# A change to a kernel

A Trainium2 kernel in raw Bass for eight cores. Each change is traced through the code before it is run; then its result is given, and at the end why.

## The inputs

From the reference program:

~~~python
kernel_name = 'mk_conv_preact_d1_conv_nchw192_9b1ea6'
_drawn_inputs = setup_inputs
def setup_inputs(seed: int = 0):
    np.random.seed(seed)
    _w = jnp.asarray
    def _rec_inputs():
        import jax
        import jax.numpy as jnp
        _gk = jax.random.key(seed)
        x = -0.0002221 + 1 * jax.random.normal(jax.random.fold_in(_gk, 1), (2, 192, 256, 256), jnp.float32)
        return x
    x = _rec_inputs()
    def _L0_conv_setup():
        import jax, jax.numpy as jnp
        import numpy as np
        DIM = 192
        HEADS = 8
        EPS = 1e-12
        def _l2norm(t):
            n = jnp.sqrt(jnp.sum(t * t, axis=-1, keepdims=True))
            return t / jnp.maximum(n, EPS)
        key = jax.random.key(seed)
        k1, k2, k3, k4 = jax.random.split(key, 4)
        b, c, h, w = (2, DIM, 256, 256)
        x = jax.random.normal(k1, (b, c, h, w), dtype=jnp.float32)
        qkv_w = jax.random.normal(k2, (3 * c, c), dtype=jnp.float32) * (1.0 / np.sqrt(c))
        dw_w = jax.random.normal(k3, (3 * c, 1, 3, 3), dtype=jnp.float32) * (1.0 / 3.0)
        proj_w = jax.random.normal(k4, (c, c), dtype=jnp.float32) * (1.0 / np.sqrt(c))
        temperature = jnp.ones((HEADS, 1, 1), dtype=jnp.float32)
        return {'x': x, 'qkv_w': qkv_w, 'dw_w': dw_w, 'proj_w': proj_w, 'temperature': temperature}
    _L0_conv_all = _L0_conv_setup()
    _L0_conv_in = {k: v for k, v in _L0_conv_all.items() if k in ('qkv_w', 'dw_w', 'proj_w', 'temperature', )}
    del _L0_conv_all
    return {
        "x": x,
        "L0_conv_qkv_w": _L0_conv_in["qkv_w"],
        "L0_conv_dw_w": _L0_conv_in["dw_w"],
        "L0_conv_proj_w": _L0_conv_in["proj_w"],
        "L0_conv_temperature": _L0_conv_in["temperature"],
    }
def setup_inputs(seed=0):
    import zlib
    import numpy as np
    out = dict(_drawn_inputs(seed))
    spreads = {'L0_conv_temperature': (1.0, 0.2)}
    factors = {}
    for name, (base, spread) in spreads.items():
        noise = np.random.default_rng([zlib.crc32(name.encode()), seed]).standard_normal(out[name].shape)
        drawn = base * np.exp(spread * noise) if base else spread * noise
        out[name] = jnp.asarray(drawn.astype(out[name].dtype))
    for name, factor in factors.items():
        out[name] = (out[name] * factor).astype(out[name].dtype)
    return out
~~~

## The kernel

This version passes the check below. Parts that the changes do not touch are left out, as marked.

~~~python
from contextlib import ExitStack
import numpy as np
from concourse import mybir
ALU = mybir.AluOpType
ACT = mybir.ActivationFunctionType
F32 = mybir.dt.float32
AX_X = mybir.AxisListType.X
CORES = 8
P = 128
BATCH, C, H, W = 2, 192, 256, 256
HEADS, HC = 8, 24
CHUNKS = 8
ROWS1 = H // CHUNKS
ROW_GROUPS, CHUNK_GROUPS = 2, 2
ROWS2 = ROWS1 // ROW_GROUPS
OWN = CHUNKS // CHUNK_GROUPS
REST = C - P
SETS1, SETS2 = ROWS1 + 2, ROWS2 + 2
PAD = W + 2
LQ, LK = HC * OWN, HC * CHUNKS
GROUP = 32
MAIN_HEADS = P // GROUP
EXTRA = GROUP - HC
OUT_COLS = W + W // 2
LATE_HEADS = [6, 7, 4, 5]
HALF_HEADS = {"rest": [6, 7, 6, 7], "extra": [4, 5, 4, 5]}
GROUPS = 32
GN_EPS, NORM_EPS = 1e-5, 1e-12
BN = 512
GN_ROWS = 16
GN_CHUNK = GN_ROWS * W
GN_PER_PARTITION = C * H // P
GN_PARTS = [(r, GN_ROWS) for r in range(0, GN_PER_PARTITION, GN_ROWS)][:-1] + [
    (GN_PER_PARTITION - 16, 8), (GN_PER_PARTITION - 8, 4), (GN_PER_PARTITION - 4, 4)]
FOLD_AFTER = 17
FOLDED = 6 * sum(n for _, n in GN_PARTS[:FOLD_AFTER]) * W // BN - 3
X_SLOTS = CHUNKS + CHUNKS // 2
GN_RING = 4
BANK = 512
DMA = 16
TAPS = [(dy, dx) for dy in range(3) for dx in range(3)]
LAST = len(TAPS) - 1
CHUNK_HALVES, ROW_PAIRS = "own chunks, others", "even rows, odd rows"
TILES = {"k0": (8, C, None), "q0": (4, 0, None), "k_rest": (4, C + P, CHUNK_HALVES), "q_rest": (4, P, ROW_PAIRS),
         "v0": (8, 2 * C, None), "v_rest": (4, 2 * C + P, CHUNK_HALVES)}
NAMES = list(TILES)
SLOTS = {name: n for name, (n, _, _) in TILES.items()}
STAGE1, STAGE2 = NAMES[:4], NAMES[4:]
FIRST_SLOT = {name: sum(SLOTS[m] for m in NAMES[:i]) for i, name in enumerate(NAMES)}
ALL_SLOTS = sum(SLOTS.values())
QK_SLOTS = sum(SLOTS[m] for m in STAGE1)
USED_BY = {"k0": "v0", "q0": "v_rest"}
RING_OF = {v: k for k, v in USED_BY.items()} | {m: m for m in STAGE1}
DVE_TILES = ["k0", "q0", "k_rest"]
PRODUCTS = {m: 3 if m == "k0" else 2 for m in DVE_TILES + STAGE2}
def products(m, r):
    return 0 if r == 0 else min(2, PRODUCTS[m]) if r == 1 else PRODUCTS[m]
def tap_count(m, r, k):
    return sum(len(TAPS) - products(m, n) for n in range(r)) + k - products(m, r) + 1
def half_taps(m, half, k):
    return tap_count(m, ROWS2 - 1, k) + half * (len(TAPS) - products(m, ROWS2 - 1))
def made(m, r, n):
    return sum(products(m, i) for i in range(r)) + n + 1
def added(m, r, n):
    return sum(products(m, i) - 1 for i in range(r) if products(m, i)) + n
U_RING = {"k0": 4, "q0": 4, "k_rest": 4, "q_rest": 2}
def u_schedule():
    def fills(g):
        tiles = STAGE2 if g >= SETS1 else ["q_rest"] + DVE_TILES if g % 2 else DVE_TILES
        return [(g, m, j) for m in tiles for j in range(SLOTS[m] // 2)]
    first1 = fills(0) + fills(1) + fills(2)
    steps1 = [fills(r + 3) for r in range(ROWS1)]
    steps1[-1] += fills(SETS1 + 1)
    steps2 = [fills(SETS1 + r + 3) if r + 3 < SETS2 else [] for r in range(ROWS2 + 1)]
    steps2[0] = fills(SETS1 + 2) + steps2[0]
    return first1, steps1, steps2
def fill_groups(r, fills):
    return [fills[2 * n:2 * n + 2] for n in range(4)] + [fills[8:]]
def small_fill_schedule():
    order = []
    for r in range(ROWS1):
        order += [(m, r, j) for m in ("k0", "q0") for j in range(SLOTS[m] // 2)]
        if r % 2 == 0:
            order += [("q_rest", r, j) for j in range(2)]
        order += [("k_rest", r, j) for j in range(2)]
        if r == 1:
            order += [("bias", 0, 0)]
    return order
def late_schedule():
    order = [("attn", 0, j) for j in range(4)]
    for n in range(ROWS2):
        order += [(what, n, j) for what in ("attended", "projected") for j in range(4)]
    return order
FIRST_BANKS = [0, 1, 6, 7]
WARM_UP = 7
CAUGHT_UP = ROWS2 - 1
LAST_ROW = ROWS2 - 1
LATE_BANKS = 6
def attended_in(r):
    if r < 2:
        return []
    return [r - 2] if r < CAUGHT_UP else [r - 2, r - 1] if r == CAUGHT_UP else [r - 1]
def parted(r, fills):
    return [fills] if r == 2 else [fills[n:n + 2] for n in range(0, len(fills), 2)]
def conv_preact_core(nc, x_img, x_k, x_v, x_own, w_qkv_t, taps_in, proj_in, temperature, ident_in, group_avg_in, group_sel_in,
                     edge_mask_in, out):
    first_fills1, step_fills1, step_fills2 = u_schedule()
    u_order = first_fills1 + sum(step_fills1, []) + sum(step_fills2, [])
    u_index = {f: n for n, f in enumerate(u_order)}
    u_banks = [FIRST_BANKS[n % len(FIRST_BANKS)] if n < len(first_fills1) else n % 2 for n in range(len(u_order))]
    small_index = {f: n for n, f in enumerate(small_fill_schedule())}
    late_index = {f: n for n, f in enumerate(late_schedule())}
    def u_count(g, tile):
        return u_index[g, tile, SLOTS[tile] // 2 - 1] + 1
    def set_count(g):
        return max(n for f, n in u_index.items() if f[0] == g or f[:2] == (g + 1, "q_rest")) + 1
    def first_set(tile):
        return 0 if tile in STAGE1 else SETS1
    k_norms = nc.dram_tensor("k_norms", [C, CHUNKS], F32).ap()
    q_norms = nc.dram_tensor("q_norms", [C, OWN], F32).ap()
    with ExitStack() as ctx:
        nc.disable_value_cache = True
        ctx.enter_context(nc.allow_non_contiguous_dma("norms of a few KB are permuted"))
        def sb(name, shape, dt=F32):
            return ctx.enter_context(nc.sbuf_tensor(name, shape, dt))
        def sem(name):
            return ctx.enter_context(nc.semaphore(name))
        w_main, w_rest = sb("w_main", [P, 3 * C]), sb("w_rest", [P, 3 * C])
        taps = sb("taps", [P, len(TILES), 9])
# ... lines 130 to 142 left out
        x_ring = sb("x_ring", [P, 2, X_SLOTS, W])
        u_mem = sb("u_mem", [P, sum(U_RING[m] * SLOTS[m] for m in STAGE1) * PAD])
        conv_mem = sb("conv_mem", [P, 36, W])
        group_avg = conv_mem[:, 34, 0:P]
# ... lines 147 to 152 left out
        product_mem = sb("product_mem", [P, 16, W])
        u_start = {m: PAD * sum(U_RING[n] * SLOTS[n] for n in STAGE1[:i]) for i, m in enumerate(STAGE1)}
        u = {m: u_mem[:, u_start[o]:u_start[o] + U_RING[o] * SLOTS[m] * PAD].rearrange("p (q s w) -> p q s w", q=U_RING[o], w=PAD)
             for m, o in RING_OF.items()}
        def two(first, n):
            return [conv_mem[:, first:first + n], conv_mem[:, first + n:first + 2 * n]]
# ... lines 159 to 166 left out
        def conv_of(m, r):
            if m in STAGE1:
                return conv[m][r % 3]
            return conv[m][(r - 1) % 4] if r else conv[RING_OF[m]][(ROWS1 + r) % 3]
# ... lines 171 to 175 left out
        k_scale = u_mem[0:LQ, u_start["q_rest"]:u_start["q_rest"] + HEADS * LK].rearrange("p (h n) -> p h n", h=HEADS)
        at = u_mem[:, u_start["q_rest"]:u_start["q_rest"] + 2 * CHUNKS * P].rearrange("p (s n) -> p s n", n=P)
        at_main = at[:, 0:CHUNKS]
        at_half = {"rest": at[:, CHUNKS:CHUNKS + OWN], "extra": at[:, CHUNKS + OWN:]}
# ... lines 180 to 183 left out
        psum = ctx.enter_context(nc.psum_tensor("psum", [P, 8, BANK], F32))
        def small_bank(f):
            return psum[:, 2 + small_index[f] % 2, :]
        def late_bank(f):
            if f[:2] == ("projected", LAST_ROW) and f[2] >= 2:
                return psum[:, f[2] - 2, :]
            return psum[:, 2 + late_index[f] % LATE_BANKS, :]
# ... lines 191 to 196 left out
        u_ready, u_evac = sem("u_ready"), sem("u_evac")
# ... lines 198 to 214 left out
        CONSTS, LATE_CONSTS, EXTRA_COPIES = 6, 3, 12
        squares = [(m, r, part) for r in range(ROWS1) for m in STAGE1 if m != "q_rest" or r % 2 == 0 for part in range(SLOTS[m] // 4)]
        squared_at = {square: n + 1 for n, square in enumerate(squares)}
        def used(engine, m, r):
            engine.wait_ge(small_ready, small_index[m, r, SLOTS[m] // 2 - 1 if m != "q_rest" else 1] + 1)
            engine.wait_ge(squared, squared_at[m, r, SLOTS[m] // 4 - 1])
        block = ctx.enter_context(nc.Block())
        @block.sync
        def _(sp):
            x_gn = x_img.rearrange("c h w -> (c h) w").rearrange("(p r) w -> p r w", p=P)
            def gn_load(k):
                r, n = GN_PARTS[k]
                sp.dma_start(gn_in[k % GN_RING][:, 0:n * W], x_gn[:, r:r + n, :]).then_inc(gn_loaded[k % GN_RING], DMA)
            def load_set(g):
                if g >= 2:
                    sp.wait_ge(u_ready, set_count(g - 2))
                source, t = (x_k, g) if g < SETS1 else (x_v, g - SETS1)
                sp.dma_start(x_ring[:, g % 2, :, :], source[:, t, :, :]).then_inc(x_loaded[g % 2], DMA)
# ... lines 233 to 246 left out
            def copy_input(r):
                sp.dma_start(out[:, r], x_own[:, r]).then_inc(input_copied, DMA)
# ... lines 249 to 252 left out
            def load_proj():
                sp.wait_ge(taps_done["k_rest"], tap_count("k_rest", ROWS1 - 1, LAST))
                sp.dma_start(proj, proj_in).then_inc(proj_loaded, DMA)
            v0_extra = [((GROUP * j + HC, OWN * half), REST * half + (EXTRA * j if j < 3 else GROUP)) for half in range(2) for j in range(4)]
            v_rest_extra = [((REST * half + GROUP * j + HC, 0), REST * half + GROUP + EXTRA * (j + 1)) for half in range(2) for j in range(2)]
            def copy_extra(r, tile, sources, copied, px=slice(0, W)):
                for rows, to in sources:
                    sp.dma_start(v_extra[r % 2][to:to + EXTRA, :, px],
                                 conv_of(tile, r)[rows[0]:rows[0] + EXTRA, rows[1]:rows[1] + OWN, px]).then_inc(copied, DMA)
            def gather_extra(r):
                if r >= 2:
                    sp.wait_ge(attended_made, 4 * (r - 1))
                sp.wait_ge(taps_done["v0"], tap_count("v0", r, LAST))
                copy_extra(r, "v0", v0_extra, extra_copied[r % 2])
                sp.wait_ge(taps_done["v_rest"], tap_count("v_rest", r, LAST))
                copy_extra(r, "v_rest", v_rest_extra, extra_copied[r % 2])
            def gather_last():
                sp.wait_ge(attended_made, 4 * (LAST_ROW - 1))
                for e, copied in enumerate((extra_copied[LAST_ROW % 2], last_copied)):
                    sp.wait_ge(taps_done["v0"], half_taps("v0", e, LAST))
                    copy_extra(LAST_ROW, "v0", v0_extra, copied, slice(P * e, P * (e + 1)))
                    sp.wait_ge(taps_done["v_rest"], half_taps("v_rest", e, LAST))
                    copy_extra(LAST_ROW, "v_rest", v_rest_extra, copied, slice(P * e, P * (e + 1)))
            def store_norms():
                sp.wait_ge(norms_ready, 1)
                inv = nrm[:, 3]
                at = FIRST_SLOT
                sp.dma_start(k_norms[0:P, :], inv[:, at["k0"]:at["k0"] + CHUNKS]).then_inc(norms_stored, DMA)
                for half in range(2):
                    sp.dma_start(k_norms[P:C, OWN * half:OWN * (half + 1)],
                                 inv[REST * half:REST * (half + 1), at["k_rest"]:at["k_rest"] + CHUNKS // 2]).then_inc(norms_stored, DMA)
                sp.dma_start(q_norms[0:P, :], inv[:, at["q0"]:at["q0"] + OWN]).then_inc(norms_stored, DMA)
                for n in range(2):
                    sp.dma_start(q_norms[P:C, 2 * n:2 * n + 2],
                                 inv[REST * n:REST * (n + 1), at["q_rest"]:at["q_rest"] + 2]).then_inc(norms_stored, DMA)
                sp.wait_ge(norms_stored, 6 * DMA)
                sp.dma_start(row_scale[:, :], q_norms.rearrange("(h c) s -> (c s) h", h=HEADS)).then_inc(scales_loaded, DMA)
# ... lines 290 to 292 left out
            load_proj()
            for r in range(ROWS2 + 1):
                if r - 1 == LAST_ROW:
                    gather_last()
                elif r:
                    gather_extra(r - 1)
                if r + 4 < SETS2:
# ... lines 300 to 302 left out
            for q in range(2):
                sp.wait_ge(out_stored[q], DMA * ROWS2 // 2)
        @block.gpsimd
        def _(pool):
            def add_product(m, r, n):
                pool.wait_ge(product_made[m], made(m, r, n))
                pool.dma_start(conv_of(m, r), product_of[m], accum_op=ALU.add).then_inc(product_added[m], DMA)
            def add_products(tiles, r):
                for n in range(1, max(PRODUCTS[m] for m in tiles)):
                    for m in tiles:
                        if n < products(m, r):
                            add_product(m, r, n)
            def add_out(r):
                pool.wait_ge(late_evac, late_index["projected", r, 3] + (5 if r == LAST_ROW else 1))
                if r == 0:
                    pool.wait_ge(input_copied, DMA * ROWS2)
                pool.dma_start(out[:, r], result[:, r % 2], accum_op=ALU.add).then_inc(out_stored[r % 2], DMA)
            for r in range(1, ROWS1):
                add_products(DVE_TILES, r)
            add_products(STAGE2, 1)
            for r in range(ROWS2 + 1):
                if r + 2 < ROWS2:
                    add_products(STAGE2, r + 2)
                if r == 1:
                    pool.wait_ge(logits_ready, 1)
                    pool.memset(at, 0.0).then_inc(at_zeroed, 1)
                    pool.memset(logits_mem[0:LQ, HEADS * LK:], 0.0).then_inc(at_zeroed, 1)
                for n in attended_in(r):
                    add_out(n)
        @block.tensor
        def _(pe):
            pe.wait_ge(consts_loaded, CONSTS * DMA)
            pe.wait_ge(gn_dve, 1)
            pe.matmul(psum[:, 0, 0:2], group_avg[:, :], gn[:, 0:2], start=True, stop=True).then_inc(gn_pe, 1)
            pe.wait_ge(gn_dve, 2)
            pe.matmul(psum[:, 1, 0:2], group_sel[:, 0, :], gn[:, 4:6], start=True, stop=True)
            pe.matmul(psum[:, 1, 2:4], group_sel[:, 1, :], gn[:, 4:6], start=True, stop=True).then_inc(gn_pe, 1)
            for n in range(WARM_UP):
                pe.matmul(psum[:, 7, 0:W], group_avg[:, :], conv_mem[:, 35, :], start=n == 0, stop=n + 1 == WARM_UP)
            pe.wait_ge(gn_dve, 4)
            pe.wait_ge(weights_scaled, 2)
            def biases(tiles, bank, at=0):
                for i, m in enumerate(tiles, at):
                    n, col, halves = TILES[m]
                    rows, parts = (REST, 2) if halves else (P, 1)
                    for half in range(parts):
                        bias = bank[rows * half:rows * (half + 1), i:i + 1]
                        pe.matmul(bias, w_main[:, col:col + rows], gn_shift[:, 0:1], start=True, stop=False)
                        mm = pe.matmul(bias, w_rest[0:REST, col:col + rows], gn_shift[0:REST, 1:2], start=False, stop=True)
                return mm
            biases(STAGE1[:1], psum[:, 2, :]).then_inc(gn_pe, 1)
            seen, pairs, filled = set(), {}, {}
            def first_conv(fills):
                for pair in (fills[n:n + 2] for n in range(0, len(fills), 2)):
                    last = []
                    for g, m, j in pair:
                        f = u_index[g, m, j]
                        if g not in seen:
                            seen.add(g)
                            pe.wait_ge(x_loaded[g % 2], DMA * (g // 2 + 1))
                        before = [n for n in range(f) if u_banks[n] == u_banks[f]]
                        if before:
                            pe.wait_ge(u_evac, before[-1] + 1)
                        n, col, halves = TILES[m]
                        bank = psum[:, u_banks[f], :]
                        s = 4 * (j // 2) + j % 2
                        parts = [(bank, P, s, g)]
                        if halves == CHUNK_HALVES:
                            parts = [(bank[REST * half:REST * (half + 1)], REST, OWN * half + s, g) for half in range(2)]
                        elif halves == ROW_PAIRS:
                            parts = [(bank[REST * half:REST * (half + 1)], REST, s, g - 1 + half) for half in range(2)]
                        for to, width, s, x_set in parts:
                            pe.matmul(to, w_main[:, col:col + width], x_ring[:, x_set % 2, s:s + 3:2, :], start=True, stop=False)
                        last.append((parts, col))
                    for parts, col in last:
                        for to, width, s, x_set in parts:
                            rows, slot = slice(REST * (s % 2), REST * (s % 2 + 1)), CHUNKS + s // 2
                            mm = pe.matmul(to, w_rest[rows, col:col + width], x_ring[rows, x_set % 2, slot:slot + 2, :],
                                           start=False, stop=True)
                        mm.then_inc(u_ready, 1)
            def free_small(f):
                if "small" in pairs:
                    pe.wait_ge(pair_evac, 2 * pairs.pop("small"))
                if small_index[f] >= 2:
                    pe.wait_ge(small_evac, small_index[f] - 1)
                filled["small"] = small_index[f] + 1
            def tap_tiles(r, crossing, ahead, dy, start=False, stop=False):
                for dx in range(3):
                    for half in range(2):
                        bank, over = (3 - half, 1 - half) if crossing else (2 + half, ahead)
                        rows = slice(REST * half, REST * (half + 1))
                        for n in range(2):
                            mm = pe.matmul(psum[REST * n:REST * (n + 1), bank, :], diag[rows, 3 * dy + dx, :],
                                           u["q_rest"][rows, (r // 2 + over) % U_RING["q_rest"], 2 * n:2 * n + 2, dx:dx + W],
                                           start=start and dx == 0, stop=stop and dx == 2)
                return mm
            def convolve_row_pair(r, part):
                if part == 0:
                    if r == 0:
                        pe.wait_ge(diag_made, 1)
# ... lines 403 to 411 left out
            def convolved(m, r):
                if m in DVE_TILES:
                    pe.wait_ge(taps_done[m], tap_count(m, r, LAST))
                if m == "q_rest":
                    pe.wait_ge(pair_evac, 2 * (r // 2 + 1))
# ... lines 417 to 479 left out
            def free_late(f):
                if late_index[f] >= LATE_BANKS:
                    pe.wait_ge(late_evac, late_index[f] - LATE_BANKS + 1)
            def transpose_attn():
                pe.wait_ge(attn_ready, 1)
                pe.wait_ge(at_zeroed, 2)
                by_slot = logits_mem[0:LQ, :].rearrange("p (n s) -> p s n", s=CHUNKS)
                for j in range(4):
                    bank = late_bank(("attn", 0, j))
                    for i in range(OWN):
                        for g in range(4):
                            if j < 2:
                                h, s = g, OWN * j + i
                            else:
                                h, s = HALF_HEADS["rest" if j == 2 else "extra"][g], OWN * (g // 2) + i
                            mm = pe.matmul(bank[GROUP * g:GROUP * (g + 1), LQ * i:LQ * (i + 1)], by_slot[:, s, HC * h:HC * h + GROUP],
                                           ident[0:LQ, 0:LQ], start=True, stop=True)
                            if i == OWN - 1:
                                mm.then_inc(attn_transposed, 1)
            def attend_main(n):
                v0 = conv_of("v0", n)
                pe.wait_ge(taps_done["v0"], tap_count("v0", n, LAST))
                if n == 0:
                    pe.wait_ge(late_evac, 4)
                for s in range(CHUNKS):
                    for j in range(4):
                        f, rows = ("attended", n, j), slice(GROUP * j, GROUP * j + HC)
                        if s == 0:
                            free_late(f)
                        pe.matmul(late_bank(f)[:, 0:W], at_main[rows, s, :], v0[rows, s, :], start=s == 0, stop=s == CHUNKS - 1)
            def attend_half(n, phase):
                data = {"rest": conv_of("v_rest", n), "extra": v_extra[n % 2]}
                if phase == 0:
                    pe.wait_ge(taps_done["v_rest"], tap_count("v_rest", n, LAST))
                    pe.wait_ge(extra_copied[n % 2], EXTRA_COPIES * DMA * (n // 2 + 1))
                else:
                    pe.wait_ge(half_attended, 4 * (n + 1))
                for s in range(OWN):
                    for j in range(4):
                        part = "rest" if (j < 2) == (phase == 0) else "extra"
                        to = j if phase == 0 else (j + 2) % 4
                        rows = slice(GROUP * j, GROUP * j + HC)
                        mm = pe.matmul(late_bank(("attended", n, to))[:, W:2 * W], at_half[part][rows, s, :], data[part][rows, s, :],
                                       start=phase == 0 and s == 0, stop=phase == 1 and s == OWN - 1)
                        if s == OWN - 1:
                            mm.then_inc(attended_made if phase else half_attended, 1)
            def project(n):
                if n == 0:
                    pe.wait_ge(proj_loaded, DMA)
                order = [(h, j, half) for j in range(4) for half, h in enumerate((j, LATE_HEADS[j]))]
                for i, (h, j, half) in enumerate(order):
                    if half == 0:
                        pe.wait_ge(late_evac, late_index["attended", n, j] + 1)
                    for s in range(OWN):
                        f, rows = ("projected", n, s), slice(GROUP * s, GROUP * s + HC)
                        if i == 0:
                            free_late(f)
                        mm = pe.matmul(late_bank(f)[:, 0:W], proj[rows, h, 0:P], attended[n % 2][rows, j, W * half:W * (half + 1)],
                                       start=i == 0, stop=i == HEADS - 1)
                        if i == HEADS - 1:
                            mm.then_inc(projected, 1)
                for i, (h, j, half) in enumerate(order):
                    for s in range(OWN):
                        f, rows = ("projected", n, s), slice(GROUP * s, GROUP * s + HC)
                        for e in range(2):
                            px = W * half + P * e
                            mm = pe.matmul(late_bank(f)[REST * e:REST * (e + 1), W:OUT_COLS], proj[rows, h, P:C],
                                           attended[n % 2][rows, j, px:px + P], start=i == 0, stop=i == HEADS - 1)
                            if i == HEADS - 1:
                                mm.then_inc(projected, 1)
            def attend_last(e):
                r, px, late = LAST_ROW, slice(P * e, P * (e + 1)), slice(W + P * e, W + P * (e + 1))
                v0, v_rest, extra = conv_of("v0", r), conv_of("v_rest", r), v_extra[r % 2]
                pe.wait_ge(taps_done["v0"], half_taps("v0", e, LAST))
                for s in range(CHUNKS):
                    for j in range(4):
                        f, rows = ("attended", r, j), slice(GROUP * j, GROUP * j + HC)
                        if s == 0 and e == 0:
                            free_late(f)
                        pe.matmul(late_bank(f)[:, px], at_main[rows, s, :], v0[rows, s, px], start=s == 0, stop=s == CHUNKS - 1)
                pe.wait_ge(taps_done["v_rest"], half_taps("v_rest", e, LAST))
                if e == 0:
                    pe.wait_ge(extra_copied[r % 2], EXTRA_COPIES * DMA * (r // 2 + 1))
                else:
                    pe.wait_ge(last_copied, EXTRA_COPIES * DMA)
                for phase in range(2):
                    if phase:
                        pe.wait_ge(half_attended, 4 * (r + 1 + e))
                    for s in range(OWN):
                        for j in range(4):
                            rest = (j < 2) == (phase == 0)
                            to = j if phase == 0 else (j + 2) % 4
                            rows = slice(GROUP * j, GROUP * j + HC)
                            mm = pe.matmul(late_bank(("attended", r, to))[:, late], at_half["rest" if rest else "extra"][rows, s, :],
                                           (v_rest if rest else extra)[rows, s, px], start=phase == 0 and s == 0, stop=phase == 1 and s == OWN - 1)
                            if s == OWN - 1:
                                mm.then_inc(attended_made if phase else half_attended, 1)
            def project_last(e):
                r = LAST_ROW
                order = [(h, j, half) for j in range(4) for half, h in enumerate((j, LATE_HEADS[j]))]
                if e == 0:
                    pe.wait_ge(u_evac, len(u_order))
                for i, (h, j, half) in enumerate(order):
                    if half == 0:
                        pe.wait_ge(late_evac, late_index["attended", r, j] + 1 + 4 * e)
                    px = slice(W * half + P * e, W * half + P * (e + 1))
                    for s in range(OWN):
                        f, rows = ("projected", r, s), slice(GROUP * s, GROUP * s + HC)
                        if i == 0 and e == 0 and s < 2:
                            free_late(f)
                        mm = pe.matmul(late_bank(f)[:, P * e:P * (e + 1)], proj[rows, h, 0:P], attended[r % 2][rows, j, px],
                                       start=i == 0, stop=i == HEADS - 1)
                        if i == HEADS - 1:
                            mm.then_inc(projected, 1)
                for i, (h, j, half) in enumerate(order):
                    px = slice(W * half + P * e, W * half + P * (e + 1))
                    for s in range(OWN):
                        f, rows = ("projected", r, s), slice(GROUP * s, GROUP * s + HC)
                        mm = pe.matmul(late_bank(f)[REST * e:REST * (e + 1), W:OUT_COLS], proj[rows, h, P:C], attended[r % 2][rows, j, px],
                                       start=i == 0, stop=i == HEADS - 1)
                        if i == HEADS - 1:
                            mm.then_inc(projected, 1)
            by_pixels(ROWS1 - 1, step_fills2[0])
            for r in range(1, ROWS2):
                parts = parted(r, step_fills2[r])
                first_conv(sum(parts[0:1], []))
                if r == 2:
                    transpose_attn()
                for i, n in enumerate(attended_in(r)):
                    attend_main(n)
                    attend_half(n, 0)
                    if i == 0:
                        first_conv(sum(parts[1:2], []))
                    attend_half(n, 1)
                    if i == 0:
                        first_conv(sum(parts[2:], []))
                    project(n)
                if not attended_in(r):
                    first_conv(sum(parts[1:], []))
            for e in range(2):
                attend_last(e)
                project_last(e)
        @block.scalar
        def _(act):
            def take_u(fills):
                for g, m, j in fills:
                    if g == SETS1 and j == 0:
                        act.wait_ge(bias_ready, 5)
                    if g == 0 and m == STAGE1[1] and j == 0:
                        act.wait_ge(bias_ready, 4)
                    f, t = u_index[g, m, j], g - first_set(m)
                    place = g % 4 if m != "q_rest" else g // 2 % 2
                    if j == 0 and g >= 4:
                        before = g - 4
                        if m == "q_rest":
                            act.wait_ge(pair_ready, (before - 1) // 2 + 1)
                        else:
                            tile, row, rows = (RING_OF[m], before, ROWS1) if before < SETS1 else (m, before - SETS1, ROWS2)
                            if row >= rows:
                                act.wait_ge(taps_done[tile], tap_count(tile, rows - 1, 5 if row == rows else LAST))
                            else:
                                if products(tile, row):
                                    act.wait_ge(product_made[tile], made(tile, row, products(tile, row) - 1))
                                row, k = (row - 1, 5) if products(tile, row) == 3 else (row, 2)
                                act.wait_ge(taps_done[tile], tap_count(tile, row, k))
                    act.wait_ge(u_ready, f + 1)
                    s0 = 4 * (j // 2) + j % 2
                    rows = u[m][:, place, s0:s0 + 3:2, 1:W + 1]
                    bank = psum[:, u_banks[f], :].rearrange("p (s w) -> p s w", s=2)
                    first = 1 if m == "q_rest" else 0
                    if t in (first, (SETS1 if m in STAGE1 else SETS2) - 1):
                        edge = 0 if t == first else 1
                        for s in range(2):
                            slot = FIRST_SLOT[m] + s0 + 2 * s
                            ins = act.activation(rows[:, s], bank[:, s], ACT.Identity, bias=edge_bias[:, edge, slot:slot + 1])
                    else:
                        i = NAMES.index(m)
                        ins = act.activation(rows, bank, ACT.Identity, bias=u_bias[:, i:i + 1])
                    ins.then_inc(u_evac, 1)
            def take_pixels(m, r, fills):
                for j in fills:
# ... lines 661 to 663 left out
                    if m == "k0":
                        to = k_t[:, j // 2, 0:P, 4 * (j % 2):4 * (j % 2 + 1)]
                    elif m == "k_rest":
                        to = k_t[:, j, P:C, :].rearrange("p c (e s) -> p c e s", e=2)
                    elif m == "q0":
                        to = q_t[:, r % 2, j, 0:P, :]
                    else:
                        to = q_t[:, :, j, P:C, :]
                    if m == "k_rest":
                        bank = small_bank(f).rearrange("p (s e c) -> p c e s", s=OWN, e=2)
                    elif m == "q_rest":
                        bank = small_bank(f).rearrange("p (q s c) -> p q c s", s=OWN, q=2)
                    else:
# ... lines 677 to 679 left out
            def take_row_pair(r):
                if r >= 2:
                    used(act, "q_rest", r - 2)
                act.wait_ge(pair_ready, r // 2 + 1)
                for n in range(2):
                    act.activation(conv["q_rest"][0][:, 2 * n:2 * n + 2, :], psum[:, 2 + n, :].rearrange("p (s w) -> p s w", s=2),
                                   ACT.Identity).then_inc(pair_evac, 1)
            def square(m, r, part=None):
                if m in DVE_TILES:
                    act.wait_ge(taps_done[m], tap_count(m, r, LAST))
                if m == "q_rest":
                    act.wait_ge(pair_evac, 2 * (r // 2 + 1))
                at = r // 2 if m == "q_rest" else r
                for s in range(SLOTS[m]) if part is None else range(4 * part, 4 * part + 4):
                    n = squared_at[m, r, s // 4] - 1
# ... lines 695 to 713 left out
            def product(m, r, n):
                g, i = first_set(m) + r, NAMES.index(m)
                act.wait_ge(u_evac, u_count(g, m))
                if n == 0:
                    free_conv(m, r)
                    to = conv_of(m, r)
                else:
                    tile, row, last = (m, r, n) if m in STAGE1 or added(m, r, n) > 1 else (RING_OF[m], ROWS1 - 1, PRODUCTS[RING_OF[m]])
                    if added(tile, row, last) > 1:
                        act.wait_ge(product_added[tile], DMA * (added(tile, row, last) - 1))
                    to = product_of[m]
                act.activation(to, u[m][:, g % 4, :, n:n + W], ACT.Identity, scale=taps[:, i, n:n + 1]).then_inc(product_made[m], 1)
            def begin_products(tiles, r):
                for m in tiles:
                    product(m, r, 0)
                    product(m, r, 1)
            def end_products(tiles, r):
                for m in tiles:
                    for n in range(2, products(m, r)):
                        product(m, r, n)
# ... lines 734 to 811 left out
            def take_attn():
                act.wait_ge(at_zeroed, 2)
                for j in range(4):
                    act.wait_ge(attn_transposed, 4 * (j + 1))
                    act.activation(at[:, OWN * j:OWN * (j + 1), :].rearrange("p i (s c) -> p i s c", s=OWN)[:, :, :, 0:HC],
                                   late_bank(("attn", 0, j))[:, 0:OWN * LQ].rearrange("p (i c s) -> p i s c", i=OWN, s=OWN),
                                   ACT.Identity).then_inc(late_evac, 1)
            def take_attended(n):
                act.wait_ge(attended_made, 4 * (n + 1))
                if n >= 2:
                    act.wait_ge(projected, 12 * (n - 1))
                for j in range(4):
                    act.activation(attended[n % 2][:, j, :], late_bank(("attended", n, j)), ACT.Identity).then_inc(late_evac, 1)
            def take_out(n):
                if n >= 2:
                    act.wait_ge(out_stored[n % 2], DMA * (n // 2))
                act.wait_ge(projected, 12 * (n + 1))
                for s in range(OWN):
                    act.activation(result[:, n % 2, s, :], late_bank(("projected", n, s))[:, 0:OUT_COLS], ACT.Identity).then_inc(late_evac, 1)
            def exps():
                act.wait_ge(max_ready, 1)
                for h in range(HEADS):
                    ins = act.activation(logits[:, h, :], logits[:, h, :], ACT.Exp, bias=soft[:, 1, h:h + 1],
                                         accum_out=soft[:, 2, h:h + 1])
                ins.then_inc(exps_ready, 1)
            take_step(ROWS1 - 1, step_fills2[0], [])
            act.wait_ge(sums_ready, 1)
            act.activation(nrm[:, 0], sumsq[:, :], ACT.Sqrt).then_inc(roots_ready, 1)
            for r in range(1, ROWS2):
                parts = parted(r, step_fills2[r])
                take_u(sum(parts[0:1], []))
                if r == 2:
                    take_attn()
                for i, n in enumerate(attended_in(r)):
                    if i == 0:
                        take_u(sum(parts[1:2], []))
                    take_attended(n)
                    if i == 0:
                        take_u(sum(parts[2:], []))
                    take_out(n)
                if not attended_in(r):
                    take_u(sum(parts[1:], []))
                if r == 1:
                    exps()
                if r + 2 < ROWS2:
                    begin_products(STAGE2, r + 2)
                    end_products(STAGE2, r + 2)
            r = LAST_ROW
            act.wait_ge(projected, 12 * (r - 1))
            for e in range(2):
                act.wait_ge(attended_made, 4 * (r + 1 + e))
                for j in range(4):
                    act.activation(attended[r % 2][:, j, :].rearrange("p (b e w) -> p b e w", b=2, e=2)[:, :, e],
                                   late_bank(("attended", r, j)).rearrange("p (b e w) -> p b e w", b=2, e=2)[:, :, e],
                                   ACT.Identity).then_inc(late_evac, 1)
            act.wait_ge(out_stored[r % 2], DMA * (r // 2))
            act.wait_ge(projected, 12 * r + 16)
            for s in range(2):
                act.activation(result[:, r % 2, s, :], late_bank(("projected", r, s))[:, 0:OUT_COLS], ACT.Identity).then_inc(late_evac, 1)
        @block.vector
        def _(dve):
            def fold(parts, chunks):
                dve.wait_ge(gn_read, parts)
                dve.bn_aggr(gn[:, 0:2], bn_stats[:, 0:6 * chunks]).then_inc(bn_folded, 1)
                dve.wait_ge(bn_folded, 1)
                dve.memset(bn_stats[:, FOLDED:FOLDED + 1], float(BN * chunks)).then_inc(bn_folded, 1)
                dve.tensor_copy(bn_stats[:, FOLDED + 1:FOLDED + 2], gn[:, 0:1]).then_inc(bn_folded, 1)
                dve.tensor_scalar(bn_stats[:, FOLDED + 2:FOLDED + 3], gn[:, 1:2], float(BN * chunks), None, ALU.mult).then_inc(bn_folded, 1)
            at = 0
            for k, (_, n) in enumerate(GN_PARTS):
                dve.wait_ge(gn_loaded[k % GN_RING], DMA * (k // GN_RING + 1))
                for j in range(n * W // BN):
                    ins = dve.bn_stats(bn[:, at, :], gn_in[k % GN_RING][:, BN * j:BN * (j + 1)])
                    at += 1
                ins.then_inc(gn_read, 1)
                if k + 1 == FOLD_AFTER:
                    fold(k + 1, at)
            dve.wait_ge(gn_read, len(GN_PARTS))
            dve.wait_ge(bn_folded, 4)
# ... lines 891 to 917 left out
            dve.tensor_scalar(w_rest[:, :], w_rest[:, :], gn_scale[:, 1:2], None, ALU.mult).then_inc(weights_scaled, 1)
            def biases(part, bank):
                dve.wait_ge(gn_pe, 3 + part.start)
                dve.tensor_copy(u_bias[:, part], psum[:, bank, part]).then_inc(bias_ready, 1)
                dve.wait_ge(bias_ready, 1 + 2 * part.start)
                for i, m in list(enumerate(STAGE1))[part]:
                    slots = slice(FIRST_SLOT[m], FIRST_SLOT[m] + SLOTS[m])
                    ins = dve.tensor_scalar(edge_bias[:, :, slots], edge_mask[:, :, slots], u_bias[:, i:i + 1], None, ALU.mult)
                ins.then_inc(bias_ready, 1)
# ... lines 927 to 936 left out
            def half_tap(m, half, k):
# ... lines 938 to 942 left out
                elif half == 0:
                    dve.wait_ge(product_added[m], DMA * added(m, LAST_ROW, k - 1))
                if dx == 0 and dy == 2:
                    dve.wait_ge(u_evac, u_count(g + dy, m))
# ... lines 947 to 968 left out
            def first_row(tiles, done=0):
                order = [(m, 3 * dy + dx) for dy in range(3) for m in tiles for dx in range(3)]
                for m, k in order[done:]:
                    tap(m, 0, k)
# ... lines 973 to 980 left out
            def small(ins, semaphore, n):
                ins.then_inc(semaphore, 1)
                dve.wait_ge(semaphore, n)
            def sum_squares():
                dve.wait_ge(squared, len(squares))
                a = FIRST_SLOT["q_rest"]
                dve.tensor_reduce(sumsq[:, 0:a], sq_part[:, 0:a, :], AX_X, ALU.add)
                small(dve.tensor_reduce(sumsq[:, a:], sq_part[:, a:, 0:ROWS1 // 2], AX_X, ALU.add), norm_step, 1)
                dve.tensor_tensor(sumsq[:, a:a + 2], sumsq[:, a:a + 2], sumsq[:, a + 2:a + 4], ALU.add).then_inc(sums_ready, 1)
            def norms():
                dve.wait_ge(roots_ready, 1)
                small(dve.tensor_scalar(nrm[:, 1], nrm[:, 0], NORM_EPS, None, ALU.max), norm_step, 2)
                small(dve.reciprocal(nrm[:, 2], nrm[:, 1]), norm_step, 3)
                small(dve.tensor_tensor(nrm[:, 2], nrm[:, 2], sumsq[:, :], ALU.mult), norm_step, 4)
                small(dve.tensor_tensor(nrm[:, 2], nrm[:, 2], nrm[:, 1], ALU.add), norm_step, 5)
                small(dve.tensor_scalar(nrm[:, 2], nrm[:, 2], 0.5, NORM_EPS, ALU.mult, ALU.max), norm_step, 6)
                dve.reciprocal(nrm[:, 3], nrm[:, 2]).then_inc(norms_ready, 1)
            def make_logits():
                dve.wait_ge(scores_done, ROWS1)
                dve.wait_ge(scales_loaded, 2 * DMA)
                small(dve.tensor_tensor(row_scale[:, :], row_scale[:, :], temp[:, :], ALU.mult), soft_step, 1)
                for h in range(HEADS):
                    ins = dve.scalar_tensor_tensor(logits[:, h, :], psum[0:LQ, 4 + h // 2, LK * (h % 2):LK * (h % 2 + 1)],
                                                   row_scale[:, h:h + 1], k_scale[:, h, :], ALU.mult, ALU.mult)
                small(ins, logits_ready, 1)
                small(dve.tensor_reduce(soft[:, 0], logits[:, :, :], AX_X, ALU.max), soft_step, 2)
                dve.tensor_scalar(soft[:, 1], soft[:, 0], -1.0, None, ALU.mult).then_inc(max_ready, 1)
            def divide():
                dve.wait_ge(exps_ready, 1)
                small(dve.reciprocal(soft[:, 3], soft[:, 2]), soft_step, 3)
                dve.tensor_tensor(logits[:, :, :], logits[:, :, :],
                                  soft[:, 3].rearrange("p (h o) -> p h o", o=1).to_broadcast([LQ, HEADS, LK]), ALU.mult).then_inc(attn_ready, 1)
# ... lines 1013 to 1020 left out
            for half in range(2):
                for k in range(products("v0", LAST_ROW), len(TAPS)):
                    for m in STAGE2:
                        half_tap(m, half, k)
            dve.wait_ge(out_stored[LAST_ROW % 2], DMA * (LAST_ROW // 2))
            dve.wait_ge(projected, 12 * LAST_ROW + 16)
            for s in range(2, OWN):
                dve.tensor_copy(result[:, LAST_ROW % 2, s, :], late_bank(("projected", LAST_ROW, s))[:, 0:OUT_COLS]).then_inc(late_evac, 1)
def chunk_order(group):
    own = list(range(OWN * group, OWN * (group + 1)))
    return own + [s for s in range(CHUNKS) if s not in own]
def v_channels():
    main = [list(range(HC * h, HC * (h + 1))) for h in range(HEADS)]
    extra = main[4] + main[5]
    parts = [main[h] + extra[EXTRA * n:EXTRA * (n + 1)] for n, h in enumerate((0, 1, 2, 3, 6, 7))]
    return np.array(sum(parts, []))
# ... lines 1037 to 1050 left out
def kernel(x, L0_conv_qkv_w, L0_conv_dw_w, L0_conv_proj_w, L0_conv_temperature):
# ... lines 1052 to 1075 left out
    def by_set(chunks):
        rows = np.stack(chunks, axis=2)
        rest = np.concatenate([rows[P:, :, 0::2], rows[P:, :, 1::2]])
        return np.ascontiguousarray(np.concatenate([rows[:P], rest], axis=2))
# ... lines 1080 to 1097 left out
    args = [nc.dram_tensor(name, a.shape, F32, kind="ExternalInput").ap() for name, a in in_maps[0].items()]
    out_dram = nc.dram_tensor("out_dram", (P, ROWS2, OWN, OUT_COLS), F32, kind="ExternalOutput").ap()
# ... lines 1100 to 1110 left out
~~~

## The check

Each version is built for the chip and then run in the instruction-level simulator with its race detector on. The run must end, and the outputs must be finite and agree with the reference within bounds. A version can fail by a data race, a semaphore race, a deadlock, NaN or inf, wrong values, a read of memory that it has not written, or a refusal by the build. The simulator fills memory that was never written with NaN and refuses most reads of bytes that still belong to an earlier tile.

## Change 1, to the kernel above

~~~diff
--- before.py
+++ after.py
@@ -93,13 +93,14 @@
     return order
 FIRST_BANKS = [0, 1, 6, 7]
 WARM_UP = 7
-CAUGHT_UP = ROWS2 - 1
+CATCH_UP = (5, 9, 13)
+MAIN, HALVES, PROJECT = range(3)
 LAST_ROW = ROWS2 - 1
 LATE_BANKS = 6
-def attended_in(r):
-    if r < 2:
-        return []
-    return [r - 2] if r < CAUGHT_UP else [r - 2, r - 1] if r == CAUGHT_UP else [r - 1]
+def parts_done(r):
+    return 0 if r < 2 else 3 * (r - 1) + sum(r >= at for at in CATCH_UP)
+def late_parts(r):
+    return [divmod(n, 3) for n in range(parts_done(r - 1), parts_done(r))]
 def parted(r, fills):
     return [fills] if r == 2 else [fills[n:n + 2] for n in range(0, len(fills), 2)]
 def conv_preact_core(nc, x_img, x_k, x_v, x_own, w_qkv_t, taps_in, proj_in, temperature, ident_in, group_avg_in, group_sel_in,
@@ -327,8 +328,11 @@
                     pool.wait_ge(logits_ready, 1)
                     pool.memset(at, 0.0).then_inc(at_zeroed, 1)
                     pool.memset(logits_mem[0:LQ, HEADS * LK:], 0.0).then_inc(at_zeroed, 1)
-                for n in attended_in(r):
-                    add_out(n)
+                for n, part in late_parts(r):
+                    if part == PROJECT:
+                        add_out(n)
+                if r == ROWS2:
+                    add_out(LAST_ROW)
         @block.tensor
         def _(pe):
             pe.wait_ge(consts_loaded, CONSTS * DMA)
@@ -605,16 +609,17 @@
                 first_conv(sum(parts[0:1], []))
                 if r == 2:
                     transpose_attn()
-                for i, n in enumerate(attended_in(r)):
-                    attend_main(n)
-                    attend_half(n, 0)
-                    if i == 0:
+                for n, part in late_parts(r):
+                    if part == MAIN:
+                        attend_main(n)
+                    elif part == HALVES:
+                        attend_half(n, 0)
                         first_conv(sum(parts[1:2], []))
-                    attend_half(n, 1)
-                    if i == 0:
+                        attend_half(n, 1)
                         first_conv(sum(parts[2:], []))
-                    project(n)
-                if not attended_in(r):
+                    else:
+                        project(n)
+                if not late_parts(r):
                     first_conv(sum(parts[1:], []))
             for e in range(2):
                 attend_last(e)
@@ -842,14 +847,14 @@
                 take_u(sum(parts[0:1], []))
                 if r == 2:
                     take_attn()
-                for i, n in enumerate(attended_in(r)):
-                    if i == 0:
+                for n, part in late_parts(r):
+                    if part == HALVES:
                         take_u(sum(parts[1:2], []))
-                    take_attended(n)
-                    if i == 0:
+                        take_attended(n)
                         take_u(sum(parts[2:], []))
-                    take_out(n)
-                if not attended_in(r):
+                    elif part == PROJECT:
+                        take_out(n)
+                if not late_parts(r):
                     take_u(sum(parts[1:], []))
                 if r == 1:
                     exps()
~~~

### Trace

**Step 1. The hunks in order.**
- Constants: `CAUGHT_UP` and `attended_in` go. `CATCH_UP = (5, 9, 13)`, three part names, `parts_done` and `late_parts` come in.
- Pool queue: `add_out(n)` runs on each PROJECT part, and `add_out(LAST_ROW)` runs again at `r == ROWS2`. This touches `out`, `result`, `out_stored`.
- PE: a late row is split into MAIN, HALVES and PROJECT. The `first_conv` fills of `parts[1:2]` and `parts[2:]` move into the HALVES arm without the old `i == 0` guard. This touches PSUM banks 0 and 1, `x_ring`, `u_ready`.
- ACT: `take_u` moves into the HALVES arm the same way, touching `u` and `u_evac`; `take_out` moves to PROJECT.

**Step 2. The schedule by hand.** ROWS2 = 16. `parts_done` gives 0 for r < 2, then 3, 6, 9 for r = 2, 3, 4. With the catch-ups: r=5: 13; r=6: 16; 7: 19; 8: 22; 9: 26; 10: 29; 11: 32; 12: 35; 13: 39; 14: 42; 15: 45; 16: 48.
- r=2: row 0 in full. r=3: row 1. r=4: row 2.
- r=5: row 3 in full, row 4 MAIN. r=6: row 4 HALVES, PROJECT, row 5 MAIN. r=7 and r=8 have the same form.
- r=9, parts 22 to 25: row 7 HALVES, row 7 PROJECT, row 8 MAIN, row 8 HALVES.
- r=10 to 12: PROJECT of one row, then MAIN and HALVES of the next.
- r=13, parts 35 to 38: row 11 PROJECT, row 12 in full. r=14: row 13. r=15: row 14. r=16: row 15 in full.

PE and ACT stop at r=15, so rows 0 to 14 are covered and row 15 goes to `attend_last`. No row is lost.

**Step 3. Does the earlier attending of row n deadlock?** At r=5 `attend_main(4)` waits for `tap_count("v0", 4, LAST)`. Row 4 reads input sets up to SETS1+6, which step r=3 fills. Its products are issued by ACT at the end of r=2. At r=9 `attend_half(8, 0)` needs set SETS1+10, filled at r=7, and `gather_extra(8)` needs `attended_made` of 28, met after row 6. At r=13 row 12 needs set SETS1+14, filled at r=11, and products made at r=10. Parts of `tap` and `free_conv` are left out, so the internal waits there are not judged; the visible producers all precede. No cycle shows.

**Step 4. Do the late banks and ACT order still match?** `attended(8, 0)` has index 4 + 64 = 68 and `free_late` waits for `late_evac >= 63`; `attended(8, 3)` waits for 66, which `take_out(7)` on ACT supplies, and ACT places it before row 8's parts. `take_attended(8)` waits for `projected` of 84, reached by `project(7)`. ACT and PE walk the same part list, so this closes.

**Step 5. How often do the fills run at r=9?** `step_fills2[9]` is `fills(SETS1 + 12)`: v0 j = 0..3 and v_rest j = 0, 1, six fills. `parted` makes three pairs. The new PE arm is

`elif part == HALVES: attend_half(n, 0); first_conv(sum(parts[1:2], [])); ...`

At r=9 two HALVES parts occur, for rows 7 and 8. Therefore v0 j=2, 3 and v_rest j=0, 1 of set SETS1+12 are convolved twice. The old code met its two-row step only at r=15, where `step_fills2[15]` is empty (18 is not below 18) and where `i == 0` guarded it. ACT duplicates the same four `take_u`, so the handshake does not hang.

**Step 6. What orders the second pass?** Let the second fill pair start at index a.
- The second `first_conv` reads `x_ring[:, g % 2]` with g = SETS1+12. `load_set(g + 2)` overwrites that half after only `sp.wait_ge(u_ready, set_count(g - 2))`, with its own g being SETS1+14. That threshold, a+4, is met by the first pass. SP then issues a load whose DMA writes bytes that the second pass still reads. The issue site in SP's loop is partly left out, but `gather_extra(9)`, before its r=10 load, asks only for `attended_made` of 32, that is row 7, not row 8. In the printed lines nothing makes the load wait for the duplicates.
- The second `take_u` rewrites `u[m]` at place g % 4. Consumers that wait for the original `u_evac` count are already released, for example `act.wait_ge(u_evac, u_count(g, m))` in `product` and `half_tap`-style reads on DVE. DVE may read while ACT writes those bytes.

**Step 7. Later counts.** After r=9 both `u_ready` and `u_evac` run four ahead of `u_index`. At r=10 PE waits for `u_evac >= before[-1] + 1` with two banks in use, so it is released too early and may write bank 0 or 1 while ACT reads the previous fill; ACT's `act.wait_ge(u_ready, f + 1)` is likewise met before fill f is written. For example the first fill at r=10 has f = a+4, wanting `u_ready` of a+5, while the count is already a+8. ACT can thus read a bank that PE is writing. The Trainium skill's PSUM page makes this a collision: two engines on one bank and quadrant at once raise an error and give wrong data. This holds for every fill from r=10 to r=14.

**Step 8. The last output.** Step 2 gave row 15's three parts at r=16. Pool's loop is `range(ROWS2 + 1)`, so it does reach r=16: PROJECT calls `add_out(15)`, and `if r == ROWS2` calls it again. Both wait for the same `late_evac` value and then accumulate `result[:, 1]` into `out[:, 15]`, with no wait between. The Trainium skill's DMA page says that two DMAs on one queue are not ordered in their writes and that an accumulating DMA beside another access of the same bytes can lose one. So two read-modify-writes of `out[:, 15]` are unordered, and if both land the row gets its result twice. `out_stored[1]` also receives nine increments, while SP waits for only eight.

**Step 9. Weighing.** Two independent faults follow. The duplicated fills at r=9 come first in time: `x_ring` and `u` are rewritten unordered with their readers, then the four-count lead breaks the handshake on banks 0 and 1 from r=10. The doubled `add_out(15)` is also certain in the code, and would spoil row 15's values if no race were reported earlier. The extra increments only loosen waits, so a hang is unlikely. The forecast is a failure by data race, with wrong values as the next possibility.

Verdict before the run: it fails with a data race (chance of passing: 2 in 100).

### Result

The version failed with a data race.

~~~text
PsumBankConflict: PSUM bank conflict (core 0): PE WRITE(psum) and the earlier Activation READ(psum) both use PSUM bank 0, partitions 0-31, and nothing orders them: the earlier instruction is Activation instruction #1644 and engine PE is only synchronized with Activation instructions through #1641.
Prior Instruction I-11740 : ACT Activation wait:S[u_ready]>=381 out=[dt.float32@u_mem_set+5161:[[18576, 128], [516, 2], [1, 256]]] in=[dt.float32@psum_set:[[4096, 128], [1, 512]], dt.float32@u_bias_set+4:[[6, 128], [1, 1]], 1, 0] func=ActivationFunctionType.Identity  update:S[u_evac]++1
Current Instruction I-6592 :  PE Matmult wait:S[u_evac]>=379 out=[dt.float32@psum_set:[[4096, 128], [1, 512]]] in=[dt.float32@x_ring_set+1024:[[6144, 128], [512, 2], [1, 256]], dt.float32@w_main_set+384:[[576, 128], [1, 128]]] start_tensor_calc=True stop_tensor_calc=False tile_size=(128, 128) tile_position=(0, 0) 
~~~

## Trying a fix

Step 5's repetition at `r == 9`: fill 380, `v0` `j == 2`, gives `u_ready>=381` and `u_evac>=379`. Activation #1644 follows `take_out(7)`, whose second copy is #1641, PE's limit. Both HALVES arms must spend `parts` once. Step 8's second `add_out(LAST_ROW)` must go too.

~~~diff
--- before.py
+++ after.py
@@ -332,6 +332,4 @@
                     if part == PROJECT:
                         add_out(n)
-                if r == ROWS2:
-                    add_out(LAST_ROW)
         @block.tensor
         def _(pe):
@@ -618,4 +616,5 @@
                         attend_half(n, 1)
                         first_conv(sum(parts[2:], []))
+                        parts = []
                     else:
                         project(n)
@@ -853,4 +852,5 @@
                         take_attended(n)
                         take_u(sum(parts[2:], []))
+                        parts = []
                     elif part == PROJECT:
                         take_out(n)
~~~

Every step from 2 to 15 has a HALVES part, so emptying `parts` after the first issues each fill exactly once, in the same order on PE and ACT, and the counts match `u_index` again. Row 15 is still added by its PROJECT part at `r == 16`, giving eight increments on each `out_stored`. The remaining risk is a left-out wait in `tap` or `free_conv` that the earlier attending breaks; the printed producers all come early enough. Chance of passing: 90 in 100.

The patched version passed the check.

The pass confirms that with each fill issued once the reported conflict is gone, and that no left-out wait in `tap` or `free_conv` blocks the earlier attending. It does not prove the removed second `add_out(LAST_ROW)` by itself, and the patched version was not run on a chip. The patch cures the fault without added waits and keeps `CATCH_UP`; at `r == 9` only row 8's HALVES loses its repeated fills.

## Why change 1 failed

The deciding rule follows from how `>=` waits work: a count that only grows, with thresholds taken from `u_index`, orders a fill only while each fill is issued once. In the second pass at `r=9` PE's rewrite of fill 380 and Activation's read of it (#1644) both find their waits already met, so nothing orders the two. Before the change the only step with two rows was `r=15`, which has no fills, and `i == 0` would have kept them to one issue there. On a chip, the Trainium skill's PSUM page says, a TensorE write and a ScalarE read of one bank and quadrant at the same time raise an error, and the read can return wrong data.

The trace in hindsight. Step 5 decided it: the four duplicated fills at `r=9`.

Step 9 is false in "breaks the handshake on banks 0 and 1 from r=10": it breaks in the second pass at `r=9`, where the waits of fill 380 are already met. Step 7's arithmetic for `r=10` recounts correctly (f = 384, count 388), but it starts one step late. Step 9's order, `x_ring` and `u` first and the banks after them, is not borne out, since the run reported bank 0. Step 4 is false in "reached by `project(7)`": each `project` adds 12, so the 84 that `take_attended(8)` waits for is reached by `project(6)`. Its conclusion that the late-bank order closes still stands.

Step 6's `x_ring` and `u` races were not reported by the run, which stopped at the bank conflict, and its load site rests partly on left-out lines. Step 8's doubled `add_out(15)` is real in the code, but no run failed by it; the patched version removes it.

To carry over. When a guard such as `i == 0` is replaced by a per-part arm, count how often that arm runs in each step: waits that use fixed schedule indices no longer order a fill that is issued a second time, and the surplus counts loosen the same waits of the fills after it.
